# Decayed key-value mixing followed by shared and top-2 routed expert MLPs

A Trainium2 kernel in raw Bass, and a series of changes to it. Each change is traced through the code, then its result is given.

The kernel works through eight batches of 256 tokens. For each batch it normalises the rows of `x_in` into `k_tok`, forms keys in PSUM, takes exponentials, runs the decayed scans `p_st` and `q_st`, and adds the quotient to the input as `x1`. The rows of `x1` are normalised into `xn`, transposed for the router and the two shared-expert halves, and stored for the top-2 routed experts, which are processed afterwards with gathered rows and accumulating stores. Weights arrive in pieces and are split into `w_hi` on ScalarE and `w_lo` on gpsimd, most of them during the batches. Each engine runs its own program, and counting semaphores such as `var1_ready`, `ktok_ready` and `xn_ready` order the work across engines, while `Marks` orders dependent instructions on one engine.

## The inputs

The reference program's inputs, by name, type and shape:

~~~text
x: float32 [8, 256, 512]
ctx_2048: float32 [8, 256, 512]
L0_xattn_w: float32 [512]
L0_xattn_u: float32 [512]
L0_ffn_gate_w: float32 [8, 512]
L0_ffn_gate_bias: float32 [8]
L0_ffn_shared_gw: float32 [1408, 512]
L0_ffn_shared_dw: float32 [512, 704]
L0_ffn_up_w: float32 [8, 704, 512]
L0_ffn_down_w: float32 [8, 512, 352]
~~~

## The kernel

This version passes the check below. Parts that the changes do not touch are left out, as marked.

~~~python
import concourse.bass as bass
from concourse import mybir
from contextlib import ExitStack
F32 = mybir.dt.float32
F32R = mybir.dt.float32r
BF16 = mybir.dt.bfloat16
FP16 = mybir.dt.float16
I32 = mybir.dt.int32
U32 = mybir.dt.uint32
ALU = mybir.AluOpType
ACT = mybir.ActivationFunctionType
AX = mybir.AxisListType
P = 128
B, T, C = 8, 256, 512
CT = C // P
TJ = T // P
TILES = B * TJ
E, TOPK = 8, 2
H = 352
HALVES = 2
HC = 3
UP = 2 * H
WCOLS = CT * UP + HC * C
# ... lines 24 to 26 left out
REGION_AT = [0, WCOLS0, WCOLS0 + WCOLS]
STEPS = TILES * TOPK + E - 1
STEPS_PAD = STEPS + 1
UNITS = HALVES + E
REGIONS = 3
PIECES = 4
PIECE = WCOLS // PIECES
PIECE0 = WCOLS0 // PIECES
SPARE_ROWS = P
PER_BATCH = TJ * HALVES
EPS = 1e-5
class Marks:
    def __init__(self, eng, sem):
        self.eng, self.sem, self.base, self.k = eng, sem, 0, 0
    def start(self, base):
        self.base, self.k = base, 0
    def mark(self, ins):
        self.k += 1
        ins.then_inc(self.sem, 1)
        return self.base + self.k
    def need(self, mark):
        self.eng.wait_ge(self.sem, mark)
def wait(eng, sem, value):
    if isinstance(value, int) and value <= 0:
        return
    eng.wait_ge(sem, value)
def piece_at(region, p, n=PIECE):
    return slice(REGION_AT[region] + p * n, REGION_AT[region] + (p + 1) * n)
def cols(start, n):
    return slice(start, start + n) if isinstance(start, int) else bass.DynSlice(start, n)
def build(nc, x, ctx_t, w_row, wu_ch, bias, weights, xn_dram, hi_dram, lo_dram, out):
    with ExitStack() as ctx:
        def sb(name, shape, dt=F32):
            return ctx.enter_context(nc.sbuf_tensor(name, shape, dt))
        def pb(name, shape, dt=F32):
            return ctx.enter_context(nc.psum_tensor(name, shape, dt))
        def sem(name):
            return ctx.enter_context(nc.semaphore(name))
# ... lines 65 to 131 left out
        w_off_f = spare_p[:, 832:832 + STEPS_PAD]
        spare_v = v_in.rearrange("p s a t -> p (s a t)")
        at_row = spare_v[:, 0:4 * P].rearrange("p (k r) -> p k r", k=4)
        at_step = spare_v[:, 4 * P:4 * P + 8 * STEPS_PAD].rearrange("p (k a s) -> p k a s", k=4, a=2)
# ... lines 136 to 144 left out
        idx_tab = step_ints[:, 128:128 + 2 * STEPS_PAD].rearrange("p (a s) -> p a s", a=2)
        w_slot = own.rearrange("p a t -> p (a t)")[:, 0:STEPS_PAD]
        tri = spare_q[:, 936:1000].bitcast(BF16)
        wrow = x1[:, 1, 0, :]
        iota_i = x1[:, 1, 1, 0:T].bitcast(I32)
        gather_col = sb("gather_col", [P, 2], I32)
        add_col = sb("add_col", [P, 2], I32)
        xg = [k_tok[:, j, :] for j in range(2)]
        ys = [ev[:, 2 * j:2 * j + 2, :].rearrange("p a t -> p (a t)") for j in range(2)]
        ky = pb("ky", [P, 2, C])
        xt_ps = pb("xt_ps", [P, 2, C])
# ... lines 156 to 158 left out
        d_ps = pb("d_ps", [P, C])
        logit_ps = ht_ps[:, HC * P:HC * P + TJ * E]
        rank_ps = xt_ps[:, 0, 0:E * TILES]
        count_ps = xt_ps[:, 0, E * TILES:E * TILES + E]
# ... lines 163 to 166 left out
        dve_passed = sem("dve_passed")
        pool_passed = sem("pool_passed")
        sp_passed = sem("sp_passed")
        act_mk = sem("act_mk")
        x_dma = [sem(f"x_dma{s}") for s in range(2)]
        v_dma = [sem(f"v_dma{s}") for s in range(2)]
        xn_dma = sem("xn_dma")
        base_dma = [sem(f"base_dma{s}") for s in range(2)]
        raw_dma = [sem(f"raw_dma{p}") for p in range(PIECES)]
        split_dma = [sem(f"split_dma{p}") for p in range(PIECES)]
        zero_dma = sem("zero_dma")
        region_dma = [sem(f"region_dma{p}") for p in range(2)]
        w_ready = sem("w_ready")
        pool_const = sem("pool_const")
        dve_const = sem("dve_const")
        split_hi = sem("split_hi")
        split_lo = sem("split_lo")
        var1_ready = sem("var1_ready")
        ktok_ready = sem("ktok_ready")
        k_done = sem("k_done")
        e2_ready = sem("e2_ready")
        own_ready = sem("own_ready")
        ev_ready = sem("ev_ready")
        x1_ready = sem("x1_ready")
        own_v_ready = sem("own_v_ready")
        v_used = sem("v_used")
        y_ready = sem("y_ready")
        y_done = sem("y_done")
        var2_ready = sem("var2_ready")
        xn_ready = sem("xn_ready")
        xt_done = sem("xt_done")
        xhi_ready = sem("xhi_ready")
        xlo_ready = sem("xlo_ready")
        logit_done = sem("logit_done")
        score_ready = sem("score_ready")
        g_done = sem("g_done")
        u_done = sem("u_done")
        silu_ready = sem("silu_ready")
        h_ready = sem("h_ready")
        ht_done = sem("ht_done")
        hhi_ready = sem("hhi_ready")
# ... lines 208 to 232 left out
        N_CONST = 5
        block = ctx.enter_context(nc.Block())
        @block.sync
        def _(sp):
            def load_x(b, s):
                sp.dma_start(x_in[:, s, :, :],
                             x[cols(b * T, T), :].rearrange("(j p) c -> p j c", p=P)).then_inc(x_dma[s], 16)
            def load_v(b, s):
                sp.dma_start(v_in[:, s, :, :],
                             ctx_t[cols(b * C, C), :].rearrange("(a p) t -> p a t", p=P)).then_inc(v_dma[s], 16)
            def load_piece(unit, p):
                wait(sp, split_lo, PIECES * (unit - 1) + p + 1)
                n = PIECE0 if isinstance(unit, int) and unit == 0 else PIECE
                sp.dma_start(w_raw[:, p, 0:n], weights[cols(unit * P, P), p * n:(p + 1) * n]
                             ).then_inc(raw_dma[p], 16)
            def store_base(t, j, s):
                sp.wait_ge(base_ready, t + 1)
                sp.dma_start(out[cols(t * P, P), :], x1[:, s, j, :]).then_inc(base_dma[s], 16)
            def store_piece(b, p):
                at = piece_at(2, p)
                sp.wait_ge(split_lo, PIECES * (HALVES + b) + p + 1)
                sp.sem_inc(sp_passed, 1)
                sp.dma_start(hi_dram[cols((E - 1 - b) * P, P), p * PIECE:(p + 1) * PIECE], w_hi[:, at].bitcast(F32)
                             ).then_inc(split_dma[p], 16)
                sp.dma_start(lo_dram[cols((E - 1 - b) * P, P), p * PIECE:(p + 1) * PIECE], w_lo[:, at].bitcast(F32)
                             ).then_inc(split_dma[p], 16)
            def batch(b, s, more):
                if more:
                    wait(sp, var2_ready, b)
                    load_x(b + 1, 1 - s)
                    wait(sp, v_used, b)
                    load_v(b + 1, 1 - s)
                if not isinstance(b, int) or b >= 2:
                    store_base(2 * b - 3, 1, s)
                for p in range(PIECES):
                    if not isinstance(b, int) or b >= 1:
                        store_piece(b - 1, p)
                    load_piece(HALVES + b, p)
                if not isinstance(b, int) or b >= 1:
                    store_base(2 * b - 2, 0, 1 - s)
                sp.wait_ge(xn_ready, b + 1)
                sp.dma_start(xn_dram[cols(b * T, T), :].rearrange("(j p) c -> p j c", p=P),
                             xn[:, :, :]).then_inc(xn_dma, 16)
            load_x(0, 0)
            sp.dma_start(wrow[0:1, :], w_row).then_inc(const_in, 16)
            sp.dma_start(wrow[32:33, :], w_row).then_inc(const_in, 16)
# ... lines 279 to 298 left out
            sp.wait_ge(split_lo, PIECES * UNITS)
            sp.sem_inc(w_ready, 1)
            for p in range(PIECES):
                sp.wait_ge(split_dma[p], 32 * (E - 1))
            def load_expert(e):
                r = (e + 2) % REGIONS
                for p in range(PIECES):
                    at = piece_at(r, p)
                    rows, part = slice(e * P, (e + 1) * P), slice(p * PIECE, (p + 1) * PIECE)
                    sp.dma_start(w_hi[:, at].bitcast(F32), hi_dram[rows, part]).then_inc(region_dma[p % 2], 16)
                    sp.dma_start(w_lo[:, at].bitcast(F32), lo_dram[rows, part]).then_inc(region_dma[p % 2], 16)
                    if p > 0:
                        sp.wait_ge(region_dma[(p - 1) % 2], 32 * (PIECES // 2 * (e - 1) + (p - 1) // 2 + 1))
                sp.wait_ge(region_dma[1], 32 * PIECES // 2 * e)
                sp.sem_inc(w_ready, 1)
            sp.wait_ge(down_done, TILES * HALVES - 1)
            load_expert(1)
            store_base(TILES - 1, 1, 1)
            sp.wait_ge(down_done, TILES * HALVES)
            load_expert(2)
            sp.wait_ge(steps_ready, 1)
            for e in range(3, E):
                until = sp.value_load(ends_i[0:1, e - 3:e - 2], min_val=1, max_val=STEPS + 1)
                sp.wait_ge(step_done, until)
                load_expert(e)
        @block.gpsimd
        def _(pool):
            mk = Marks(pool, pool_mk)
            def norm(dst, src, n):
                pool.sem_inc(pool_passed, 1)
                for j in range(TJ):
                    last = pool.tensor_scalar(dst[:, j, :], src[:, j, :], moments[:, n, j, 0:1], rstd[:, n, j:j + 1],
                                              ALU.subtract, ALU.mult)
                return last
            a = mk.mark(pool.memset(ident[:, :], 0.0))
            pool.memset(h_sb[:, :, :], 0.0)
            pool.memset(p_st[:, :, :], 0.0)
            pool.memset(q_st[:, :, :], 0.0)
            pool.memset(minus_half[:, :], -0.5)
            pool.iota(iota_i[:, :], pattern=[[1, T]], base=0, channel_multiplier=0)
            b = mk.mark(pool.iota(row_ii[:, :], pattern=[[0, 1]], base=0, channel_multiplier=1))
            mk.need(b)
            pool.affine_select(out=ident[:, :], in_=ident[:, :], compare_op=ALU.not_equal, fill=1.0,
                               base=0, pattern=[[-1, P]], channel_multiplier=1).then_inc(pool_const, 1)
            def rstd_of(n):
                var = moments[:, n, :, 1:2].rearrange("p j o -> p (j o)")
                pool.sem_inc(pool_passed, 1)
                d = mk.mark(pool.tensor_scalar(rstd[:, n, :], var, EPS, None, ALU.add))
                mk.need(d)
                return pool.tensor_tensor(rstd[:, n, :], rstd[:, n, :], minus_half[:, :], ALU.pow)
            def keys(b, s):
                wait(pool, var1_ready, b + 1)
                mk.need(mk.mark(rstd_of(0)))
                wait(pool, k_done, 2 * b)
                norm(k_tok, x_in[:, s], 0).then_inc(ktok_ready, 1)
            def tokens(b, s):
                wait(pool, var2_ready, b + 1)
                mk.need(mk.mark(rstd_of(1)))
                wait(pool, xn_dma, 16 * b)
                wait(pool, xt_done, 2 * b)
                norm(xn, x1[:, s], 1).then_inc(xn_ready, 1)
            def own_value(b, s):
                wait(pool, own_ready, b + 1)
                wait(pool, ev_ready, b + 1)
                pool.sem_inc(pool_passed, 1)
                pool.tensor_tensor(v_in[:, s, :, :], v_in[:, s, :, :], own[:, :, :], ALU.mult
                                   ).then_inc(own_v_ready, 1)
            def split(unit, region, p):
                n = PIECE0 if region == 0 else PIECE
                at = piece_at(region, p, n)
                pool.wait_ge(split_hi, PIECES * unit + p + 1)
                pool.tensor_tensor(w_lo[:, at], w_raw[:, p, 0:n], w_hi[:, at].bitcast(F32), ALU.subtract
                                   ).then_inc(split_lo, 1)
            def batch(b, s, more):
                own_value(b, s)
                for p in range(PIECES):
                    split(HALVES + b - 1, 2, p)
                if more:
                    keys(b + 1, 1 - s)
                tokens(b, s)
            keys(0, 0)
            for p in range(PIECES):
                split(0, 0, p)
            own_value(0, 0)
            keys(1, 1)
            tokens(0, 0)
            for p in range(PIECES):
                split(1, 1, p)
            per0 = mk.k
            batch(1, 1, True)
            start2, per = mk.k, mk.k - per0
            with pool.Fori(0, 2) as i:
                mk.start(start2 + 2 * per * i)
                batch(2 * i + 2, 0, True)
                batch(2 * i + 3, 1, True)
                assert mk.k == 2 * per
            mk.start(start2 + 4 * per)
            batch(6, 0, True)
            batch(7, 1, False)
            for p in range(PIECES):
                split(UNITS - 1, 2, p)
            pool.wait_ge(idx_ready, 1)
            pool.wait_ge(xn_dma, 16 * B)
            pool.wait_ge(zero_dma, 16)
            def gather(s, k, par):
                if not isinstance(s, int) or s >= 2:
                    pool.wait_ge(xg_dma[par], 16 * k)
                pool.tensor_copy(gather_col[:, par:par + 1], idx_tab[:, 0, cols(s, 1)]).then_inc(idx_set, 1)
                pool.wait_ge(idx_set, s + 1)
                wait(pool, b_xt_done, s - 1)
                pool.sem_inc(pool_passed, 1)
                pool.indirect_dma_start(
                    xg[par], None, xn_dram[:, :],
                    bass.IndirectOffsetOnAxis(ap=gather_col[:, par:par + 1].bitcast(U32), axis=0)
                    ).then_inc(xg_dma[par], 16)
            def add(s, par):
                wait(pool, add_dma, 16 * s)
                pool.tensor_copy(add_col[:, par:par + 1], idx_tab[:, 1, cols(s, 1)]).then_inc(add_set, 1)
                pool.wait_ge(add_set, s + 1)
                pool.wait_ge(ys_ready, s + 1)
                pool.sem_inc(pool_passed, 1)
                pool.indirect_dma_start(
                    out[:, :], bass.IndirectOffsetOnAxis(ap=add_col[:, par:par + 1].bitcast(U32), axis=0),
                    ys[par], None, compute_op=ALU.add).then_inc(add_dma, 16)
# ... lines 423 to 440 left out
        def _(act):
            def split(unit, region, p, k):
                n = PIECE0 if region == 0 else PIECE
                at = piece_at(region, p, n)
                act.wait_ge(raw_dma[p], 16 * k)
                if region == 2 and not (isinstance(unit, int) and unit <= HALVES):
                    act.wait_ge(split_dma[p], 32 * (unit - HALVES))
                act.activation(w_hi[:, at], w_raw[:, p, 0:n], ACT.Copy).then_inc(split_hi, 1)
            def part_exp(b, k, s):
                wait(act, y_ready, 2 * b)
                key = [ky[:, c // 2, (c % 2) * T:(c % 2) * T + T] for c in range(CT)]
                for h in range(2):
                    wait(act, k_done, 2 * b + h + 1)
                    for c in (2 * h, 2 * h + 1):
                        last = act.activation(e2[:, c, :], key[c], ACT.Exp, bias=state_log[:, c:c + 1])
                    last.then_inc(e2_ready, 1)
                for c in range(CT):
                    last = act.activation(own[:, c, :], key[c], ACT.Exp, bias=own_log[:, c:c + 1])
                last.then_inc(own_ready, 1)
            def unit(n, u, tile=None):
                par = u % 2
                wait(act, g_done, n + 1)
                wait(act, h_ready, n - 1)
                if tile is not None and u % HALVES == 0:
                    act.activation(score.rearrange("p t e -> p (t e)")[:, cols(tile * E, E)],
                                   g_ps[:, H:H + E], ACT.Copy)
                act.activation(silu_g[:, par, :], g_ps[:, 0:H], ACT.Silu).then_inc(silu_ready, 1)
                wait(act, ht_done, n + 1)
                wait(act, down_done, n - 1)
                act.activation(h_hi[:, par, :, :].rearrange("p a t -> p (a t)"), ht_ps[:, 0:HC * P], ACT.Copy
                               ).then_inc(hhi_ready, 1)
            def part_x(b, k, s):
                for j in range(TJ):
                    wait(act, xt_done, 2 * b + j + 1)
                    wait(act, down_done, PER_BATCH * (b - 1))
                    act.activation(x_hi[:, s, j, :, :].rearrange("p a t -> p (a t)"), xt_ps[:, j, :], ACT.Copy
                                   ).then_inc(xhi_ready, 1)
            def batch(b, k, s, units):
                part_exp(b, k, s)
                for u in range(PER_BATCH):
                    if not isinstance(b, int) or b >= 1:
                        split(HALVES + b - 1, 2, u, HALVES + b)
                    if units:
                        unit(PER_BATCH * (b - 1) + u, u, 2 * (b - 1) + u // 2)
                part_x(b, k, s)
            for p in range(PIECES):
                split(0, 0, p, 1)
            act.wait_ge(dve_const, 1)
            act.activation(decay[:, :], decay[:, :], ACT.Exp).then_inc(act_mk, 1)
            part_exp(0, 0, 0)
            for p in range(PIECES):
# ... lines 492 to 507 left out
            def turned(s, par):
                wait(act, b_xt_done, s + 1)
                wait(act, b_u_done, s - 1)
                act.activation(x_hi[:, par, 0, :, :].rearrange("p a t -> p (a t)"), xt_ps[:, par, :], ACT.Copy
                               ).then_inc(b_xhi_ready, 1)
            def gate(s, par):
                wait(act, b_g_done, s + 1)
                wait(act, b_h_ready, s - 1)
                act.activation(silu_g[:, par, :], g_ps[:, 0:H], ACT.Silu).then_inc(b_silu_ready, 1)
            def hidden(s, par):
                wait(act, b_turn_done, s + 1)
                wait(act, step_done, s)
                act.activation(h_hi[:, par, :, :].rearrange("p a t -> p (a t)"), ht_ps[:, 0:HC * P], ACT.Copy
                               ).then_inc(b_hhi_ready, 1)
            def result(s, par):
                wait(act, step_done, s + 2)
                wait(act, add_dma, 16 * (s - 1))
                act.activation(ys[par], d_ps[:, :], ACT.Copy, scale=w_slot[:, cols(s, 1)]).then_inc(ys_ready, 1)
            def pair(i):
                for par in (1, 0):
                    s = 2 * i + 2 - par
                    gate(s, par)
                    turned(s + 1, 1 - par)
                    result(s - 1, 1 - par)
                    hidden(s, par)
# ... lines 533 to 549 left out
        def _(dve):
            mk = Marks(dve, dve_mk)
            dve.wait_ge(const_in, 16 * N_CONST)
            a = mk.mark(dve.tensor_scalar(lift[:, :], w_ch[:, :], 0.0, None, ALU.max))
            dve.tensor_scalar(decay[:, :], w_ch[:, :], 0.0, None, ALU.min)
            mk.need(a)
            a = mk.mark(dve.tensor_tensor(lift[:, :], lift[:, :], u_ch[:, :], ALU.add))
            mk.need(a)
            dve.tensor_scalar(own_log[:, :], lift[:, :], 0.0, None, ALU.min)
            dve.tensor_scalar(state_log[:, :], lift[:, :], 0.0, -1.0, ALU.max, ALU.mult).then_inc(dve_const, 1)
            c0 = mk.mark(dve.memset(neg_w[:, :].bitcast(F32), 0.0))
            dve.memset(ramp[:, :].bitcast(F32), 0.0)
            for row in (0, 32):
                c1 = mk.mark(dve.tensor_scalar(wrow[row:row + 1, :], wrow[row:row + 1, :], -1.0, 0.0,
                                               ALU.mult, ALU.min))
            mk.need(c1)
            for row in (0, 32):
                c2 = mk.mark(dve.tensor_copy(neg_w[row:row + 1, :], wrow[row:row + 1, :]))
            mk.need(c2)
            dve.tensor_tensor(neg_w[32:33, :], wrow[32:33, :], neg_w[32:33, :].bitcast(F32), ALU.subtract)
            dve.wait_ge(pool_const, 1)
            for row in (0, 32):
                dve.tensor_copy(ramp[row:row + 1, :], iota_i[row:row + 1, :])
            mk.mark(dve.tensor_copy(iota_f[:, :], iota_i[:, :]))
            dve.memset(ones8[:, :], 1.0).then_inc(dve_const, 1)
            def moments_of(n, src):
                for j in range(TJ):
                    m = mk.mark(dve.bn_stats(stats[:, n, j, :], src[:, j, :]))
                mk.need(m)
                dve.sem_inc(dve_passed, 1)
                for j in range(TJ):
                    last = dve.bn_aggr(moments[:, n, j, :], stats[:, n, j, :])
                return last
            def key_moments(b, k, s):
                wait(dve, x_dma[s], 16 * (k + 1))
                wait(dve, ktok_ready, b)
                moments_of(0, x_in[:, s]).then_inc(var1_ready, 1)
            def unit_h(n, u):
                par = u % 2
                wait(dve, u_done, n + 1)
                wait(dve, silu_ready, n + 1)
                wait(dve, ht_done, n - 1)
                dve.tensor_tensor(h_sb[:, par, 0:H], silu_g[:, par, :], u_ps[:, 0:H], ALU.mult
                                  ).then_inc(h_ready, 1)
            def unit_lo(n, u):
                par = u % 2
                wait(dve, hhi_ready, n + 1)
                dve.tensor_tensor(h_lo[:, par, :, :].rearrange("p a t -> p (a t)"), ht_ps[:, 0:HC * P],
                                  h_hi[:, par, :, :].rearrange("p a t -> p (a t)").bitcast(F32), ALU.subtract
                                  ).then_inc(hlo_ready, 1)
            def unit(n, u):
                unit_h(n, u)
                unit_lo(n, u)
            def add_base(n, j, s):
                wait(dve, down_done, n + 1)
                dve.tensor_tensor(x1[:, s, j, :], x1[:, s, j, :], d_ps[:, :], ALU.add).then_inc(base_ready, 1)
            def half(buf, h):
                return buf[:, 2 * h:2 * h + 2, :]
            def batch(b, k, s, units, more):
                n0 = PER_BATCH * (b - 1)
                wait(dve, v_dma[s], 16 * (k + 1))
                dve.tensor_copy(p_st[:, :, 0:1], v_in[:, s, :, 0:1])
                for h in range(2):
                    wait(dve, e2_ready, 2 * b + h + 1)
                    m_ev = mk.mark(dve.tensor_tensor(half(ev, h), half(e2, h), v_in[:, s, 2 * h:2 * h + 2, :],
                                                     ALU.mult))
                mk.need(m_ev)
                dve.sem_inc(ev_ready, 1)
                if isinstance(b, int) and b == 0:
                    dve.wait_ge(zero_dma, 16)
                    dve.memset(q_st[:, :, 0:1], 1.0)
                for c in range(CT):
                    dve.tensor_tensor_scan(p_st[:, c, 1:T], decay[:, c:c + 1].broadcast_to([P, T - 1]),
                                           ev[:, c, 0:T - 1], 0.0, ALU.mult, ALU.add)
                for c in range(CT):
                    m_scan = mk.mark(dve.tensor_tensor_scan(
                        q_st[:, c, 1:T], decay[:, c:c + 1].broadcast_to([P, T - 1]),
                        e2[:, c, 0:T - 1], 0.0, ALU.mult, ALU.add))
                if units:
                    unit_h(n0, 0)
                wait(dve, own_ready, b + 1)
                wait(dve, own_v_ready, b + 1)
                mk.need(m_scan)
                for h in range(2):
                    m_den = mk.mark(dve.tensor_tensor(half(own, h), half(q_st, h), half(own, h), ALU.add))
                if units:
                    unit_lo(n0, 0)
                    if not isinstance(b, int) or b >= 2:
                        add_base(n0 - 1, 1, s)
                mk.need(m_den)
                dve.reciprocal(half(e2, 0), half(own, 0))
                if units:
                    unit_h(n0 + 1, 1)
                for h in range(2):
                    num = dve.tensor_tensor(half(ev, h), half(p_st, h), v_in[:, s, 2 * h:2 * h + 2, :], ALU.add)
                num.then_inc(v_used, 1)
                if units:
                    unit_lo(n0 + 1, 1)
                m_rec = mk.mark(dve.reciprocal(half(e2, 1), half(own, 1)))
                if units:
                    unit_h(n0 + 2, 2)
                mk.need(m_rec)
                for h in range(2):
                    y = dve.tensor_tensor(half(ev, h), half(ev, h), half(e2, h), ALU.mult)
                    y.then_inc(y_ready, 1)
                if units:
                    unit_lo(n0 + 2, 2)
                    add_base(n0 + 1, 0, 1 - s)
                if more:
                    key_moments(b + 1, k if s == 0 else k + 1, 1 - s)
                wait(dve, y_done, b + 1)
                if not isinstance(b, int) or b >= 2:
                    dve.wait_ge(base_dma[s], 32 * k)
                m_x1 = mk.mark(dve.tensor_tensor(x1[:, s, :, :], x_in[:, s, :, :], ky[:, :, :], ALU.add))
                mk.need(m_x1)
                dve.sem_inc(x1_ready, 1)
                moments_of(1, x1[:, s]).then_inc(var2_ready, 1)
                if units:
                    unit_h(n0 + 3, 3)
                    unit_lo(n0 + 3, 3)
                for j in range(TJ):
                    wait(dve, xhi_ready, 2 * b + j + 1)
                    dve.tensor_tensor(x_lo[:, s, j, :, :].rearrange("p a t -> p (a t)"), xt_ps[:, j, :],
                                      x_hi[:, s, j, :, :].rearrange("p a t -> p (a t)").bitcast(F32),
                                      ALU.subtract).then_inc(xlo_ready, 1)
            key_moments(0, 0, 0)
            dve.wait_ge(act_mk, 1)
            batch(0, 0, 0, False, True)
            per0 = mk.k
            batch(1, 0, 1, True, True)
            start2, per = mk.k, mk.k - per0
            with dve.Fori(0, 2) as i:
                mk.start(start2 + 2 * per * i)
                batch(2 * i + 2, i + 1, 0, True, True)
                batch(2 * i + 3, i + 1, 1, True, True)
                assert mk.k == 2 * per
            mk.start(start2 + 4 * per)
            batch(6, 3, 0, True, True)
            batch(7, 3, 1, True, False)
            def bc(ap, dim, n):
                shape = list(ap.shape)
                shape.insert(dim, n)
                return ap.unsqueeze(dim).broadcast_to(shape)
            def chain(ins):
                mk.need(mk.mark(ins))
            def scores():
                dve.wait_ge(score_ready, 2)
                chain(dve.tensor_scalar(score[:, :, :], score[:, :, :], 1.0, None, ALU.add))
                chain(dve.reciprocal(score[:, :, :], score[:, :, :]))
                chain(dve.tensor_tensor(biased[:, :, :], score[:, :, :], bc(bias_sb[:, :], 1, TILES), ALU.add))
                for t in range(TILES):
                    m = mk.mark(dve.max(top_v[:, t, :], biased[:, t, :]))
                mk.need(m)
                for t in range(TILES):
                    m = mk.mark(dve.max_index(top_i[:, t, :], top_v[:, t, :], biased[:, t, :]))
                mk.need(m)
                chain(dve.tensor_copy(top_f[:, :, :], top_i[:, :, 0:TOPK]))
            def choose():
                for k in range(TOPK):
                    m = mk.mark(dve.tensor_tensor(onehot[:, :, k, :], bc(iota_f[:, 0:E], 1, TILES),
                                                  bc(top_f[:, :, k], 2, E), ALU.is_equal))
                mk.need(m)
                chain(dve.tensor_tensor(chosen.rearrange("p e t -> p t e"), onehot[:, :, 0, :],
                                        onehot[:, :, 1, :], ALU.add))
# ... lines 714 to 717 left out
                chain(dve.tensor_tensor_scan(flat(upto[:, :, :]), flat(first0[:, :, :]), flat(chosen[:, :, :]),
                                             0.0, ALU.mult, ALU.add))
                dve.tensor_copy(total_b[:, :], upto[:, :, TILES - 1])
                dve.memset(ones_b[:, :], 1.0)
                dve.tensor_copy(row_id[:, :], row_ii[:, :])
                dve.tensor_scalar(row_id1[:, :], row_ii[:, :], 1.0, None, ALU.add)
                dve.tensor_scalar(dump, row_ii[:, :], float(B * T + 1), None, ALU.add)
                chain(dve.tensor_tensor(before_b[:, :], flat(upto[:, :, :]), flat(chosen[:, :, :]), ALU.subtract))
                dve.tensor_scalar(tri[:, :], iota_f[:, 0:P], row_id[:, 0:1], None, ALU.is_gt
                                  ).then_inc(chosen_ready, 1)
            def gates():
                for k in range(TOPK):
                    m = mk.mark(dve.tensor_tensor(picked[:, :, k, :], onehot[:, :, k, :], score[:, :, :], ALU.mult))
                mk.need(m)
                chain(dve.reduce_sum(w_top[:, :, :], picked[:, :, :, :], AX.X))
                chain(dve.tensor_tensor(w_sum[:, :], w_top[:, :, 0], w_top[:, :, 1], ALU.add))
                chain(dve.reciprocal(w_sum[:, :], w_sum[:, :]))
                dve.tensor_tensor(w_tok[:, :, :], w_top[:, :, :], bc(w_sum[:, :], 2, TOPK), ALU.mult)
                dve.tensor_scalar(token_id[:, :], iota_f[:, 0:TILES], float(P), row_id1[:, 0:1], ALU.mult, ALU.add)
# ... lines 737 to 799 left out
            def turned(s, par):
                wait(dve, b_xhi_ready, s + 1)
                dve.tensor_tensor(x_lo[:, par, 0, :, :].rearrange("p a t -> p (a t)"), xt_ps[:, par, :],
                                  x_hi[:, par, 0, :, :].rearrange("p a t -> p (a t)").bitcast(F32),
                                  ALU.subtract).then_inc(b_xlo_ready, 1)
            def hidden(s, par):
                wait(dve, b_u_done, s + 1)
                wait(dve, b_silu_ready, s + 1)
                wait(dve, b_turn_done, s - 1)
                dve.tensor_tensor(h_sb[:, par, 0:H], silu_g[:, par, :], u_ps[:, 0:H], ALU.mult
                                  ).then_inc(b_h_ready, 1)
            def hidden_lo(s, par):
                wait(dve, b_hhi_ready, s + 1)
                dve.tensor_tensor(h_lo[:, par, :, :].rearrange("p a t -> p (a t)"), ht_ps[:, 0:HC * P],
                                  h_hi[:, par, :, :].rearrange("p a t -> p (a t)").bitcast(F32), ALU.subtract
                                  ).then_inc(b_hlo_ready, 1)
            def step(s, par, more):
                hidden(s, par)
                if more:
                    turned(s + 1, 1 - par)
                hidden_lo(s, par)
# ... lines 821 to 830 left out
        def _(pe):
            def keys(b, k, s):
                wait(pe, ktok_ready, b + 1)
                wait(pe, x1_ready, b)
                for h in range(2):
                    for c in (2 * h, 2 * h + 1):
                        region = ky[:, h, (c % 2) * T:(c % 2) * T + T]
                        pe.matmul(region, neg_w[:, c * P:(c + 1) * P], ramp[:, :], start=True, stop=False)
                        for j in range(TJ):
                            last = pe.matmul(region[:, j * P:(j + 1) * P], k_tok[:, j, c * P:(c + 1) * P],
                                             ident[:, :], start=False, stop=(j == TJ - 1))
                    last.then_inc(k_done, 1)
            def y_turn(b):
                for h in range(2):
                    wait(pe, y_ready, 2 * b + h + 1)
                    for j in range(TJ):
                        for c in (2 * h, 2 * h + 1):
                            last = pe.transpose(ky[:, j, c * P:(c + 1) * P], ev[:, c, j * P:(j + 1) * P],
                                                ident[:, :])
                last.then_inc(y_done, 1)
            def x_turn(b):
                wait(pe, xn_ready, b + 1)
                wait(pe, xlo_ready, 2 * b)
                for j in range(TJ):
                    for c in range(CT):
                        last = pe.transpose(xt_ps[:, j, c * P:(c + 1) * P], xn[:, j, c * P:(c + 1) * P],
                                            ident[:, :])
                    last.then_inc(xt_done, 1)
            def product(dst, pairs, first=True, final=True):
                n = len(pairs)
                for i, (a_hi, a_lo, b_hi, b_lo) in enumerate(pairs):
                    pe.matmul(dst, a_hi, b_hi, start=(first and i == 0), stop=False)
                    pe.matmul(dst, a_hi, b_lo, start=False, stop=False)
                    last = pe.matmul(dst, a_lo, b_hi, start=False, stop=(final and i == n - 1))
                return last
            def logits(b, s):
                wait(pe, xlo_ready, 2 * b + 2)
                wait(pe, hlo_ready, PER_BATCH * b)
                at = [slice(c * UP0 + H, c * UP0 + H + E) for c in range(CT)]
                for j in range(TJ):
                    last = product(logit_ps[:, j * E:(j + 1) * E],
                                   [(x_hi[:, s, j, c, :], x_lo[:, s, j, c, :], w_hi[:, at[c]], w_lo[:, at[c]])
                                    for c in range(CT)])
                last.then_inc(logit_done, 1)
            def unit(n, u, s, logit_batches=None, first=False):
                j, half, par = u // HALVES, u % HALVES, u % 2
                if u == 0:
                    wait(pe, xlo_ready, (n + PER_BATCH) // 2 if isinstance(n, int) else logit_batches * 2)
                wait(pe, silu_ready, n)
                width = UP0 if half == 0 else UP
# ... lines 881 to 894 left out
                for c in range(HC):
                    last = pe.transpose(ht_ps[:, c * P:(c + 1) * P], h_sb[:, par, c * P:(c + 1) * P], ident[:, :])
                last.then_inc(ht_done, 1)
            def down(n, half):
                wait(pe, hlo_ready, n + 1)
                if half == 0:
                    tile = (n // 2) if isinstance(n, int) else None
                    wait(pe, base_ready, tile if tile is not None else down_tile[0])
                at = REGION_AT[half] + CT * (UP0 if half == 0 else UP)
                part = [slice(at + c * C, at + (c + 1) * C) for c in range(HC)]
                product(d_ps[:, :],
                        [(h_hi[:, half, c, :], h_lo[:, half, c, :], w_hi[:, part[c]], w_lo[:, part[c]])
                         for c in range(HC)],
                        first=(half == 0), final=(half == 1)).then_inc(down_done, 1)
            down_tile = [None]
            def batch(b, s, units, more):
                n0 = PER_BATCH * (b - 1)
                for u in range(units):
                    if u == 3:
                        y_turn(b)
                    down_tile[0] = 2 * (b - 1) + (u - 1) // 2
                    unit(n0 + u, u, 1 - s, b, first=(isinstance(b, int) and b == 1 and u == 0))
                if not units:
                    y_turn(b)
                if more:
                    keys(b + 1, None, None)
                x_turn(b)
                if not more:
                    logits(b, s)
# ... lines 924 to 949 left out
            def turn_x(s, k, par):
                wait(pe, xg_dma[par], 16 * (k + 1))
                wait(pe, b_xlo_ready, s - 1)
                for c in range(CT):
                    last = pe.transpose(xt_ps[:, par, c * P:(c + 1) * P], xg[par][:, c * P:(c + 1) * P],
                                        ident[:, :])
                last.then_inc(b_xt_done, 1)
            def up(s, par):
                need = pe.value_load(w_need[0:1, cols(s, 1)], min_val=1, max_val=E)
                off = pe.value_load(w_off[0:1, cols(s, 1)], min_val=0, max_val=REGION_AT[2])
                pe.wait_ge(w_ready, need)
                wait(pe, b_xlo_ready, s + 1)
                wait(pe, b_silu_ready, s)
# ... lines 963 to 970 left out
            def down_step(s, par):
                off = pe.value_load(w_off[0:1, cols(s, 1)], min_val=0, max_val=REGION_AT[2])
                wait(pe, b_hlo_ready, s + 1)
                wait(pe, ys_ready, s)
                product(d_ps[:, :],
                        [(h_hi[:, par, c, :], h_lo[:, par, c, :],
                          w_hi[:, bass.DynSlice(off + (DOWN0 + c * C), C)],
                          w_lo[:, bass.DynSlice(off + (DOWN0 + c * C), C)]) for c in range(HC)]
                        ).then_inc(step_done, 1)
            def turn_h(s, par):
                wait(pe, b_h_ready, s + 1)
                wait(pe, b_hlo_ready, s)
                for c in range(HC):
                    last = pe.transpose(ht_ps[:, c * P:(c + 1) * P], h_sb[:, par, c * P:(c + 1) * P], ident[:, :])
                last.then_inc(b_turn_done, 1)
            pe.wait_ge(steps_ready, 1)
            pe.wait_ge(idx_ready, 1)
# ... lines 988 to 993 left out
            def pair(i):
                for par in (1, 0):
                    s = 2 * i + 2 - par
                    up(s, par)
                    turn_x(s + 1, i + 1, 1 - par)
                    down_step(s - 1, 1 - par)
                    turn_h(s, par)
# ... lines 1001 to 1011 left out
def kernel(**inputs):
# ... lines 1013 to 1018 left out
    def unit(up, down):
        w = np.zeros((P, WCOLS0), np.float32)
        n = CT * up.shape[0]
        w[:, :n] = up.T.reshape(CT, P, up.shape[0]).transpose(1, 0, 2).reshape(P, n)
        d = np.zeros((HC * P, C), np.float32)
        d[:H] = down.T
        w[:, n:n + HC * C] = d.reshape(HC, P, C).transpose(1, 0, 2).reshape(P, HC * C)
        return w
# ... lines 1027 to 1040 left out
    args = [nc.dram_tensor(n, v.shape, mb.dt.float32, kind="ExternalInput").ap() for n, v in arrays.items()]
    args.append(nc.dram_tensor("xn_scratch", (B * T, C), mb.dt.float32).ap())
    for part in ("hi", "lo"):
        args.append(nc.dram_tensor(f"w_{part}_scratch", (E * P, WCOLS), mb.dt.float32).ap())
    args.append(nc.dram_tensor("out_dram", (B * T + SPARE_ROWS, C), mb.dt.float32, kind="ExternalOutput").ap())
# ... lines 1046 to 1049 left out
~~~

## The check

Each version is built for the chip and then run in the instruction-level simulator with its race detector on. The run must end, and the outputs must be finite and agree with the reference within bounds. A version can fail by a data race (a PSUM bank conflict among them), a semaphore race, a deadlock, NaN or inf, wrong values, a read of memory that it has not written, or a refusal by the build. The simulator fills memory that was never written with NaN and refuses most reads of bytes that still belong to an earlier tile.

## Change 1, to the kernel above

~~~diff
--- before.py
+++ after.py
@@ -184,6 +184,8 @@
         var1_ready = sem("var1_ready")
         ktok_ready = sem("ktok_ready")
         k_done = sem("k_done")
+        rstd1_ready = sem("rstd1_ready")
+        rstd2_ready = sem("rstd2_ready")
         e2_ready = sem("e2_ready")
         own_ready = sem("own_ready")
         ev_ready = sem("ev_ready")
@@ -324,12 +326,6 @@
         @block.gpsimd
         def _(pool):
             mk = Marks(pool, pool_mk)
-            def norm(dst, src, n):
-                pool.sem_inc(pool_passed, 1)
-                for j in range(TJ):
-                    last = pool.tensor_scalar(dst[:, j, :], src[:, j, :], moments[:, n, j, 0:1], rstd[:, n, j:j + 1],
-                                              ALU.subtract, ALU.mult)
-                return last
             a = mk.mark(pool.memset(ident[:, :], 0.0))
             pool.memset(h_sb[:, :, :], 0.0)
             pool.memset(p_st[:, :, :], 0.0)
@@ -346,17 +342,12 @@
                 d = mk.mark(pool.tensor_scalar(rstd[:, n, :], var, EPS, None, ALU.add))
                 mk.need(d)
                 return pool.tensor_tensor(rstd[:, n, :], rstd[:, n, :], minus_half[:, :], ALU.pow)
-            def keys(b, s):
+            def rstd1(b):
                 wait(pool, var1_ready, b + 1)
-                mk.need(mk.mark(rstd_of(0)))
-                wait(pool, k_done, 2 * b)
-                norm(k_tok, x_in[:, s], 0).then_inc(ktok_ready, 1)
-            def tokens(b, s):
+                rstd_of(0).then_inc(rstd1_ready, 1)
+            def rstd2(b):
                 wait(pool, var2_ready, b + 1)
-                mk.need(mk.mark(rstd_of(1)))
-                wait(pool, xn_dma, 16 * b)
-                wait(pool, xt_done, 2 * b)
-                norm(xn, x1[:, s], 1).then_inc(xn_ready, 1)
+                rstd_of(1).then_inc(rstd2_ready, 1)
             def own_value(b, s):
                 wait(pool, own_ready, b + 1)
                 wait(pool, ev_ready, b + 1)
@@ -374,14 +365,14 @@
                 for p in range(PIECES):
                     split(HALVES + b - 1, 2, p)
                 if more:
-                    keys(b + 1, 1 - s)
-                tokens(b, s)
-            keys(0, 0)
+                    rstd1(b + 1)
+                rstd2(b)
+            rstd1(0)
             for p in range(PIECES):
                 split(0, 0, p)
             own_value(0, 0)
-            keys(1, 1)
-            tokens(0, 0)
+            rstd1(1)
+            rstd2(0)
             for p in range(PIECES):
                 split(1, 1, p)
             per0 = mk.k
@@ -582,8 +573,16 @@
                 return last
             def key_moments(b, k, s):
                 wait(dve, x_dma[s], 16 * (k + 1))
-                wait(dve, ktok_ready, b)
                 moments_of(0, x_in[:, s]).then_inc(var1_ready, 1)
+            def norm(dst, src, n):
+                for j in range(TJ):
+                    last = dve.tensor_scalar(dst[:, j, :], src[:, j, :], moments[:, n, j, 0:1], rstd[:, n, j:j + 1],
+                                             ALU.subtract, ALU.mult)
+                return last
+            def keys(b, s):
+                wait(dve, rstd1_ready, b + 1)
+                wait(dve, k_done, 2 * b)
+                norm(k_tok, x_in[:, s], 0).then_inc(ktok_ready, 1)
             def unit_h(n, u):
                 par = u % 2
                 wait(dve, u_done, n + 1)
@@ -645,6 +644,8 @@
                 num.then_inc(v_used, 1)
                 if units:
                     unit_lo(n0 + 1, 1)
+                if more:
+                    key_moments(b + 1, k if s == 0 else k + 1, 1 - s)
                 m_rec = mk.mark(dve.reciprocal(half(e2, 1), half(own, 1)))
                 if units:
                     unit_h(n0 + 2, 2)
@@ -656,7 +657,7 @@
                     unit_lo(n0 + 2, 2)
                     add_base(n0 + 1, 0, 1 - s)
                 if more:
-                    key_moments(b + 1, k if s == 0 else k + 1, 1 - s)
+                    keys(b + 1, 1 - s)
                 wait(dve, y_done, b + 1)
                 if not isinstance(b, int) or b >= 2:
                     dve.wait_ge(base_dma[s], 32 * k)
@@ -666,6 +667,11 @@
                 moments_of(1, x1[:, s]).then_inc(var2_ready, 1)
                 if units:
                     unit_h(n0 + 3, 3)
+                wait(dve, rstd2_ready, b + 1)
+                wait(dve, xn_dma, 16 * b)
+                wait(dve, xt_done, 2 * b)
+                norm(xn, x1[:, s], 1).then_inc(xn_ready, 1)
+                if units:
                     unit_lo(n0 + 3, 3)
                 for j in range(TJ):
                     wait(dve, xhi_ready, 2 * b + j + 1)
@@ -673,6 +679,7 @@
                                       x_hi[:, s, j, :, :].rearrange("p a t -> p (a t)").bitcast(F32),
                                       ALU.subtract).then_inc(xlo_ready, 1)
             key_moments(0, 0, 0)
+            keys(0, 0)
             dve.wait_ge(act_mk, 1)
             batch(0, 0, 0, False, True)
             per0 = mk.k
~~~

The change moves `norm` from gpsimd to the vector engine, leaves gpsimd only `rstd_of` of the normalisation, announced by `rstd1_ready` and `rstd2_ready`, and calls `key_moments` earlier in the batch. Two things are to be checked: whether each `norm` reads the `moments` and `rstd` of its own batch, and whether the vector engine's waits on `rstd1_ready`, `rstd2_ready` and `xt_done` can always be met.

For batch b + 1, `moments_of(0, ...)` writes `moments[:, 0]` and its last `bn_aggr` raises `var1_ready` to b + 2. `rstd1(b + 1)` waits for that value, computes `rstd[:, 0]` and raises `rstd1_ready` to b + 2, which `keys(b + 1, 1 - s)` awaits before `norm`. The next write of `moments[:, 0]` is in batch b + 1, behind that `norm` on VectorE, and `mk.need(m_x1)`, which waits for a VectorE instruction issued after the `norm`, stands between them. Only that write lets gpsimd replace `rstd[:, 0]`. Index 1 passes through `var2_ready` and `rstd2_ready`, both at b + 1, so each `norm` reads its own batch.

The moved `key_moments` call stands above `keys`, so `var1_ready` is b + 2 before VectorE waits. On gpsimd `rstd1(b + 1)` follows the splits; from batch 1, ScalarE's fourth split follows its `unit(n0 + 2)`, which uses `unit_h(n0 + 2, 2)`, printed above `keys`. `rstd2(b)` then needs only `var2_ready` b + 1, raised above its wait. For `xt_done` 2b, batch b - 1 ended by waiting for `xhi_ready` 2b, which `part_x` raises after `xt_done` 2b. Each of these waits is met.

Verdict: it passes the check.

Result: the version passed the check.

## Change 2, to the kernel above

~~~diff
--- before.py
+++ after.py
@@ -645,6 +645,8 @@
                 num.then_inc(v_used, 1)
                 if units:
                     unit_lo(n0 + 1, 1)
+                if more:
+                    key_moments(b + 1, k if s == 0 else k + 1, 1 - s)
                 m_rec = mk.mark(dve.reciprocal(half(e2, 1), half(own, 1)))
                 if units:
                     unit_h(n0 + 2, 2)
~~~

The change inserts a call of `key_moments` for the next batch after `unit_lo(n0 + 1, 1)`, and keeps the call that follows `add_base`. Two things are to be checked: whether the count of `var1_ready` agrees with the value that gpsimd's `keys` waits for in each batch, and whether every write of `stats` and `moments` is ordered against gpsimd's reads in `rstd_of` and `norm`.

`key_moments(0, 0, 0)` raises `var1_ready` to 1, and each `batch` with `more` now adds 2, so it stands at 3 after batch 0. `keys(1, 1)` waits for 2, which the inserted call supplies. `keys` for batch 2 waits for 3, which batch 0's second call already supplies, so that value no longer proves that batch 2's statistics exist. This fault belongs to batch 1 and is met after the next one.

In batch 0 the inserted call releases gpsimd, whose `rstd_of(0)` reads `moments[:, 0, :, 1:2]`. VectorE goes on through the second `reciprocal` and the `y` products, where `mk.need(m_rec)` awaits only VectorE's own marks, into the kept call. There `wait(dve, ktok_ready, b)` has b = 1, already met by `keys(0, 0)`. The last gpsimd work awaited is `own_v_ready` 1, which precedes `keys(1, 1)`.

`stats` is safe inside `moments_of`, but `bn_aggr` overwrites `moments[:, 0]` unordered against that read. Both calls use the same `x_in[:, 1]`, so a chip would rewrite equal numbers here; the race detector still requires the order.

Verdict: it fails with a data race.

Result: the version failed with a data race.

~~~text
RaceCondition: Single-core race (core 0)
WRITE(moments) without proper synchronization with prior op READ(moments) which is Pool instruction #23, but this WRITE is only synchronized with Pool instructions through #22.
Prior Instruction I-630 :  PL TensorScalarPtr out=[dt.float32@rstd_set:[[4, 128], [1, 2]]] in=[dt.float32@moments_set+1:[[8, 128], [2, 2]], 0.00001] op0=AluOpType.add reverse0=False op1=AluOpType.bypass reverse1=False apply_transpose=False is_tensor_scalar_addr=False is_scalar_tensor_tensor=False is_tensor_tensor_scan=False negate_second_output=False  update:S[pool_mk]++1
Current Instruction I-1663 : DVE BNStatsAggregate out=[dt.float32@moments_set:[[8, 128], [1, 2]]] in=[dt.float32@stats_set:[[24, 128], [1, 6]]] 
~~~

## Change 3, on top of change 1

~~~diff
--- before.py
+++ after.py
@@ -190,8 +190,9 @@
         own_ready = sem("own_ready")
         ev_ready = sem("ev_ready")
         x1_ready = sem("x1_ready")
-        own_v_ready = sem("own_v_ready")
-        v_used = sem("v_used")
+        own_used = sem("own_used")
+        p_ready = sem("p_ready")
+        num_ready = sem("num_ready")
         y_ready = sem("y_ready")
         y_done = sem("y_done")
         var2_ready = sem("var2_ready")
@@ -262,7 +263,7 @@
                 if more:
                     wait(sp, var2_ready, b)
                     load_x(b + 1, 1 - s)
-                    wait(sp, v_used, b)
+                    wait(sp, num_ready, b)
                     load_v(b + 1, 1 - s)
                 if not isinstance(b, int) or b >= 2:
                     store_base(2 * b - 3, 1, s)
@@ -348,12 +349,16 @@
             def rstd2(b):
                 wait(pool, var2_ready, b + 1)
                 rstd_of(1).then_inc(rstd2_ready, 1)
-            def own_value(b, s):
+            def numerator(b, s):
                 wait(pool, own_ready, b + 1)
                 wait(pool, ev_ready, b + 1)
                 pool.sem_inc(pool_passed, 1)
-                pool.tensor_tensor(v_in[:, s, :, :], v_in[:, s, :, :], own[:, :, :], ALU.mult
-                                   ).then_inc(own_v_ready, 1)
+                m = mk.mark(pool.tensor_tensor(v_in[:, s, :, :], v_in[:, s, :, :], own[:, :, :], ALU.mult))
+                mk.need(m)
+                pool.sem_inc(own_used, 1)
+                wait(pool, p_ready, b + 1)
+                pool.sem_inc(pool_passed, 1)
+                pool.tensor_tensor(ev[:, :, :], p_st[:, :, :], v_in[:, s, :, :], ALU.add).then_inc(num_ready, 1)
             def split(unit, region, p):
                 n = PIECE0 if region == 0 else PIECE
                 at = piece_at(region, p, n)
@@ -361,16 +366,16 @@
                 pool.tensor_tensor(w_lo[:, at], w_raw[:, p, 0:n], w_hi[:, at].bitcast(F32), ALU.subtract
                                    ).then_inc(split_lo, 1)
             def batch(b, s, more):
-                own_value(b, s)
+                numerator(b, s)
                 for p in range(PIECES):
+                    if p == 2 and more:
+                        rstd1(b + 1)
                     split(HALVES + b - 1, 2, p)
-                if more:
-                    rstd1(b + 1)
                 rstd2(b)
             rstd1(0)
             for p in range(PIECES):
                 split(0, 0, p)
-            own_value(0, 0)
+            numerator(0, 0)
             rstd1(1)
             rstd2(0)
             for p in range(PIECES):
@@ -617,9 +622,11 @@
                 if isinstance(b, int) and b == 0:
                     dve.wait_ge(zero_dma, 16)
                     dve.memset(q_st[:, :, 0:1], 1.0)
+                wait(dve, num_ready, b)
                 for c in range(CT):
-                    dve.tensor_tensor_scan(p_st[:, c, 1:T], decay[:, c:c + 1].broadcast_to([P, T - 1]),
-                                           ev[:, c, 0:T - 1], 0.0, ALU.mult, ALU.add)
+                    scan = dve.tensor_tensor_scan(p_st[:, c, 1:T], decay[:, c:c + 1].broadcast_to([P, T - 1]),
+                                                  ev[:, c, 0:T - 1], 0.0, ALU.mult, ALU.add)
+                scan.then_inc(p_ready, 1)
                 for c in range(CT):
                     m_scan = mk.mark(dve.tensor_tensor_scan(
                         q_st[:, c, 1:T], decay[:, c:c + 1].broadcast_to([P, T - 1]),
@@ -627,7 +634,7 @@
                 if units:
                     unit_h(n0, 0)
                 wait(dve, own_ready, b + 1)
-                wait(dve, own_v_ready, b + 1)
+                wait(dve, own_used, b + 1)
                 mk.need(m_scan)
                 for h in range(2):
                     m_den = mk.mark(dve.tensor_tensor(half(own, h), half(q_st, h), half(own, h), ALU.add))
@@ -639,9 +646,6 @@
                 dve.reciprocal(half(e2, 0), half(own, 0))
                 if units:
                     unit_h(n0 + 1, 1)
-                for h in range(2):
-                    num = dve.tensor_tensor(half(ev, h), half(p_st, h), v_in[:, s, 2 * h:2 * h + 2, :], ALU.add)
-                num.then_inc(v_used, 1)
                 if units:
                     unit_lo(n0 + 1, 1)
                 if more:
@@ -649,6 +653,7 @@
                 m_rec = mk.mark(dve.reciprocal(half(e2, 1), half(own, 1)))
                 if units:
                     unit_h(n0 + 2, 2)
+                wait(dve, num_ready, b + 1)
                 mk.need(m_rec)
                 for h in range(2):
                     y = dve.tensor_tensor(half(ev, h), half(ev, h), half(e2, h), ALU.mult)
~~~

The change moves the numerator's addition into `ev` from the vector engine to gpsimd, replaces `own_v_ready` and `v_used` with `own_used`, `p_ready` and `num_ready`, and places `rstd1` among the splits. Two things are to be checked: whether gpsimd has finished reading `p_st` before any of it, column 0 included, is rewritten, and whether gpsimd's waits on `p_ready` and `var1_ready` can always be met.

gpsimd reads `p_st` in the `ev` sum that ends `numerator(b, s)`, and its completion raises `num_ready` to b + 1. In batch b + 1 VectorE rewrites column 0 with `dve.tensor_copy(p_st[:, :, 0:1], v_in[:, s, :, 0:1])`, above the `wait(dve, num_ready, b)` that guards the scans. Batch b, however, contains `wait(dve, num_ready, b + 1)` ahead of its `y` products, and the copy stands behind that wait on the same engine. Column 0 and the scans both follow the read.

The last `p_st` scan raises `p_ready` to b + 1. VectorE reaches it before `wait(dve, own_used, b + 1)`, needing from gpsimd only the previous batch's `num_ready`, so gpsimd's wait is met. `var1_ready` b + 2 comes from `key_moments(b + 1, ...)`, above the wait for `num_ready` b + 1; the `own_used` it needs is raised before gpsimd waits for `p_ready`. From batch 1, `rstd1` precedes splits 2 and 3. SP awaits those for later pieces, after issuing `load_x(b + 1, 1 - s)`, and ScalarE's current pieces were loaded after the previous unit's splits. No circle forms.

Verdict: it passes the check.

Result: the version passed the check.
